# A change to a kernel

A Trainium2 kernel in raw Bass. Each change is traced through the code before it is run; then its result is given, and at the end why.

## The inputs

The reference program's inputs, by name, type and shape:

~~~text
x: float32 [8, 256, 512]
ctx_2048: float32 [8, 256, 512]
L0_attn_Wq: float32 [16, 512, 32]
L0_attn_bq: float32 [16, 32]
L0_attn_Wk: float32 [16, 512, 32]
L0_attn_bk: float32 [16, 32]
L0_attn_Wv: float32 [16, 512, 32]
L0_attn_bv: float32 [16, 32]
L0_attn_Wo: float32 [512, 512]
L0_attn_bo: float32 [512]
L0_xattn_ssm_kernel: float32 [32, 512]
L0_xattn_D: float32 [32]
L0_ffn_router_weight: float32 [8, 512]
L0_ffn_gate_up_proj: float32 [8, 704, 512]
L0_ffn_down_proj: float32 [8, 512, 352]
L0_ffn_sh_gate_w: float32 [1408, 512]
L0_ffn_sh_up_w: float32 [1408, 512]
L0_ffn_sh_down_w: float32 [512, 1408]
L0_ffn_shared_gate_w: float32 [1, 512]
L1_attn_Wq: float32 [512, 512]
L1_attn_bq: float32 [512]
L1_attn_Wk: float32 [512, 128]
L1_attn_bk: float32 [128]
L1_attn_Wv: float32 [512, 128]
L1_attn_bv: float32 [128]
L1_attn_Wo: float32 [512, 512]
L1_attn_bo: float32 [512]
L1_xattn_Wq: float32 [512, 512]
L1_xattn_bq: float32 [512]
L1_xattn_Wk: float32 [512, 512]
L1_xattn_bk: float32 [512]
L1_xattn_Wv: float32 [512, 512]
L1_xattn_bv: float32 [512]
L1_xattn_Wo: float32 [512, 512]
L1_xattn_bo: float32 [512]
L1_ffn_w_gate: float32 [2048, 512]
L1_ffn_w_up: float32 [2048, 512]
L1_ffn_w_down: float32 [512, 2048]
~~~

## The kernel

This version passes the check below. Parts that the changes do not touch are left out, as marked.

~~~python
from contextlib import ExitStack
import numpy as np
import concourse.bass as bass
from concourse import mybir
from concourse.alu_op_type import AluOpType as ALU
F32 = mybir.dt.float32
F32R = mybir.dt.float32r
BF16 = mybir.dt.bfloat16
I32 = mybir.dt.int32
F8 = mybir.dt.float8e4
ACT = mybir.ActivationFunctionType
AX_X = mybir.AxisListType.X
P = 128
B, T, D = 8, 256, 512
NT = T // P
KC = D // P
# ... lines 17 to 21 left out
FI = 2048
# ... lines 23 to 27 left out
class Steps:
# ... lines 29 to 34 left out
    def after(self, k=None):
# ... lines 36 to 38 left out
class Room:
# ... lines 40 to 46 left out
    def sb(self, name, shape, dt):
        return self.ctx.enter_context(self.nc.sbuf_tensor(f"{self.tag}_{name}", shape, dt))
    def ps(self, name, shape, dt):
        return self.ctx.enter_context(self.nc.psum_tensor(f"{self.tag}_{name}", shape, dt))
    def sem(self, name):
        self.sems.append(self.nc.alloc_semaphore(name=f"{self.tag}_{name}"))
# ... lines 53 to 59 left out
class Consts:
    def __init__(self, room):
        self.ident = room.sb("ident", [P, P], F32)
        self.ident16 = room.sb("ident16", [P, P], BF16)
# ... lines 64 to 66 left out
def fill_consts(nc, c):
    with nc.Block() as block:
        @block.gpsimd
        def _(pool):
# ... lines 71 to 79 left out
            nc.gpsimd.tensor_copy(c.ident16[:, :], c.ident[:, :]).then_inc(c.filled, 1)
def wait(eng, sem, count):
    if not isinstance(count, int) or count > 0:
        eng.wait_ge(sem, count)
def attention(nc, c, tag, kind, x_in, x_out, w):
# ... lines 85 to 90 left out
    with ExitStack() as ctx:
        room = Room(nc, ctx, tag)
        sb, sem = room.sb, room.sem
# ... lines 94 to 107 left out
        x_sb = sb("x_sb", [P, NT, D], F32)
# ... lines 109 to 163 left out
        y_ready, y_stored = sem("y_ready"), sem("y_stored")
# ... lines 165 to 181 left out
        class Round:
            def __init__(self, b, units=True, has_next=True, has_prev=True):
# ... lines 184 to 192 left out
                elif not has_prev:
                    self.base, self.base_hi = n, nh
                elif units:
# ... lines 196 to 236 left out
        def _(sp):
            def load(b):
                sp.dma_start(x_sb[:, :, :], batch_of(x_rows, b)).then_inc(x_loaded, 16)
                if cross:
                    wait(sp, c_lo, b)
                    sp.dma_start(c_sb[:, :, :], w["ct"][bass.ds(b, 1)].rearrange("o (k p) t -> p (o k) t", p=P)).then_inc(c_loaded, 16)
            def run(r):
# ... lines 244 to 266 left out
                if r.units:
                    wait(sp, xr_used, r.b)
                    sp.dma_start(xr_sb[:, :, :], batch_of(x_rows, r.b)).then_inc(xr_loaded, 16)
                if r.has_prev:
                    sp.wait_ge(y_ready, r.b)
# ... lines 272 to 275 left out
        def _(pool):
# ... lines 277 to 283 left out
            def run(r):
                if r.units:
                    wait(pool, ring_full, r.b * RING)
# ... lines 287 to 335 left out
        def _(pe):
            pe.wait_ge(zeroed, 1 if gqa else 2)
            def run(r):
# ... lines 339 to 353 left out
                def turn16(out, src):
                    out = out.bitcast(BF16).rearrange("p (k t) -> p k t", t=T)
                    for t in range(NT):
                        for k in range(KC):
                            last = nc.tensor.transpose(out[:, k, t * P:(t + 1) * P], src[:, t, k * P:(k + 1) * P],
                                                       c.ident16[:, :])
# ... lines 360 to 363 left out
                def do(job):
# ... lines 365 to 368 left out
                    wait(pe, job_done, r.count(job) - 1 - held)
                    if what in NEEDS and i < len(NEEDS[what]):
                        pe.wait_ge(job_done, r.count(NEEDS[what][i]))
                    if what == "X":
                        if i == 0:
                            pe.wait_ge(x_loaded, b * 16 + 32)
                        last = transposed(out, i, x_sb)
                    elif what == "OT":
                        pe.wait_ge(ring_done, b * RING)
                        last = transposed(out, i, o_sb)
                    elif what == "V":
# ... lines 380 to 383 left out
                    elif what == "Q":
                        weights("wq")
                        last = project(out, "wq", xT, i)
                    elif what == "KV":
                        weights("wkv")
                        last = project(out[:, 0:2 * KV], "wkv", xT, i)
                    elif what == "Y":
                        weights("wo")
                        last = project(out, "wo", oT, i)
                    elif what == "QK":
# ... lines 394 to 398 left out
                    elif what == "TQ":
                        pe.wait_ge(rotated, (b + 1) * 2 + 1)
                        last = turn16(out, q16[:, :, :])
                    elif what == "TK":
# ... lines 403 to 405 left out
                def scores(n):
# ... lines 407 to 414 left out
                    wait(pe, exp_ready, b * U + n - 1)
# ... lines 416 to 418 left out
                    for a in range(halves):
# ... lines 420 to 425 left out
                        if causal and gqa:
                            nc.tensor.matmul(o, c.ident16[:, :], c.mask4[:, 0:hh, 2 * P - ks:2 * P],
                                             start=True, stop=False)
                        for i, (ql, kr) in enumerate(passes):
                            last = nc.tensor.matmul(o, ql[:, g, q], kr[:, g, a * hh:(a + 1) * hh, 0:ks],
                                                    start=not (causal and gqa) and i == 0, stop=i == len(passes) - 1)
                            if causal and not gqa and i == 0:
                                nc.tensor.matmul(o[:, :, ks - P:ks], c.ident16[:, :], c.mask4[:, 0:hh, P:2 * P],
                                                 start=False, stop=False)
                    last.then_inc(s_full, 1)
                def turn(n, b):
                    pe.wait_ge(exp_ready, b * U + n + 1)
                    for ci, (m, i, blocks) in enumerate(chunks):
# ... lines 439 to 441 left out
                        wait(pe, ring_done, b * RING + at - 1)
# ... lines 443 to 446 left out
                def values(n, b):
# ... lines 448 to 451 left out
                    wait(pe, ring_done, b * RING + at - 1)
# ... lines 453 to 472 left out
                for n in range(U):
# ... lines 474 to 476 left out
                    elif r.has_prev:
# ... lines 478 to 484 left out
                    elif r.has_prev:
# ... lines 486 to 490 left out
        def _(act):
            def run(r):
                b = r.b
                def split_context():
                    act.wait_ge(c_loaded, b * 16 + 32)
                    wait(act, job_full, r.base)
# ... lines 497 to 558 left out
        def _(dve):
            def run(r):
                b = r.b
                def empty(job):
# ... lines 563 to 573 left out
                    elif what == "QK":
                        wait(dve, qk_ready, (b + 1) * NG + i - 1)
# ... lines 576 to 579 left out
                    elif what == "V":
                        wait(dve, v_last_ready, b + 1)
                        last = nc.vector.tensor_tensor(v_new[:, i, :], ps, bv_row[:, :], ALU.add)
                    elif what == "Q":
                        last = nc.vector.tensor_tensor(q_sb[:, i, :], ps, bq_row[:, :], ALU.add)
                    elif what == "KV":
                        wait(dve, v_last_ready, b + 1)
                        for dst, n in ((k_sb, slice(0, KV)), (v_new, slice(KV, 2 * KV))):
                            last = nc.vector.tensor_tensor(dst[:, i, :], ps[:, n], bkv_row[:, n], ALU.add)
                    elif what == "TQ":
                        last = nc.vector.tensor_copy(qT[:, :, :], ps.bitcast(BF16).rearrange("p (k t) -> p k t", t=T))
                    elif what == "TK":
# ... lines 592 to 597 left out
                    elif what == "Y":
# ... lines 599 to 645 left out
                def normalise(n, b):
                    g, tt = units[n]
                    nc.vector.reciprocal(rsum[:, n % 2, :], rowsum[:, n % 4, :]).then_inc(inverted, 1)
                    dve.wait_ge(inverted, b * U + n + 1)
                    at = ring.index(("out", n, 0))
                    dve.wait_ge(ring_full, b * RING + at + 1)
                    o = ring_ps[:, at % 2, 0:P].rearrange("p (h d) -> p h d", d=DH)
                    dst = o_sb[:, tt, g * P:(g + 1) * P].rearrange("p (h d) -> p h d", d=DH)
                    rs = rsum[:, n % 2, :].unsqueeze(2).to_broadcast([P, HG, DH])
                    nc.vector.scalar_tensor_tensor(dst, o, out_scale, rs, ALU.mult, ALU.mult).then_inc(ring_done, 1)
                def layernorm(stage_of):
# ... lines 657 to 663 left out
                    elif stage_of == 1:
# ... lines 665 to 669 left out
                    elif stage_of == 2:
                        dve.wait_ge(mean_ready, b)
                        nc.vector.tensor_scalar(veps[:, :], mv[:, :, 1], LN_EPS, None, ALU.add).then_inc(var_ready, 1)
                    elif stage_of == 3:
                        dve.wait_ge(rstd_ready, b)
                        wait(dve, y_stored, 16 * b - 16)
# ... lines 676 to 678 left out
                        last.then_inc(y_ready, 1)
                if not r.units:
                    if r.has_prev:
                        normalise(U - 2, b - 1)
                        copy_turned(U - 1, b - 1)
                        normalise(U - 1, b - 1)
# ... lines 685 to 715 left out
                for n in range(U):
                    row_max(n)
                    if n >= 2:
                        normalise(n - 2, b)
                    elif r.has_prev:
                        normalise(U + n - 2, b - 1)
# ... lines 722 to 724 left out
                    elif r.has_prev:
                        copy_turned(U - 1, b - 1)
                    empty(JOBS_T[n])
                    if gqa and r.has_next:
                        if n == 4:
                            times_cos(0)
                        elif n == 5:
                            times_cos(1)
                            rotate(0)
                        elif n == 6:
# ... lines 735 to 738 left out
LC = D // P
# ... lines 740 to 743 left out
def convolution(nc, c, tag, x_in, x_out, kernels, gains, keys, sorted_x, sorted_y):
    with ExitStack() as outer:
        room = Room(nc, outer, tag)
        sb, sem = room.sb, room.sem
        x_sb = sb("x_sb", [P, B * NT, D], F32)
# ... lines 749 to 751 left out
        N = B * NT
        with ExitStack() as ctx:
            room = Room(nc, ctx, tag + "a")
            t_ps = room.ps("t_ps", [P, 2, LC, P], F32)
# ... lines 756 to 760 left out
            def _(sp):
                for u in range(2):
                    sp.dma_start(x_sb[:, u * NT:(u + 1) * NT, :], x_batches[u]).then_inc(x_loaded[u], 16)
                with sp.Fori(1, B // 2) as i:
                    for u in range(2):
                        b = i * 2 + u
                        sp.wait_ge(x_loaded[u], i * 16)
                        sp.dma_start(x_sb[:, bass.ds(b * NT, NT), :],
                                     x_batches[bass.ds(b, 1)].rearrange("o p t d -> (o p) t d")).then_inc(x_loaded[u], 16)
            @block.tensor
            def _(pe):
                for n in range(N):
# ... lines 773 to 775 left out
                    for k in range(LC):
                        last = nc.tensor.transpose(t_ps[:, n % 2, k, :], x_sb[:, n, k * P:(k + 1) * P], c.ident[:, :])
                    last.then_inc(turned, 1)
            @block.vector
            def _(dve):
                dve.sem_inc(copied, 2)
                with dve.Fori(0, N // 2) as i:
                    for u in range(2):
# ... lines 784 to 786 left out
                        nc.vector.tensor_scalar(dst, t_ps[:, u, :, :], 1.0, None, ALU.mult).then_inc(copied, 1)
# ... lines 788 to 947 left out
        with ExitStack() as ctx:
# ... lines 949 to 957 left out
            t_ps = room.ps("t_ps", [P, 2, D], F32)
# ... lines 959 to 961 left out
            y_ready, idle = sem("y_ready"), sem("idle")
            block = ctx.enter_context(nc.Block())
            @block.sync
            def _(sp):
                def store(i, u):
                    n = i * 2 + u
                    sp.wait_ge(y_ready, n + 3)
# ... lines 969 to 989 left out
            def _(pe):
                with pe.Fori(0, N // 2) as i:
                    for u in range(2):
# ... lines 993 to 995 left out
                        for k in range(LC):
                            last = nc.tensor.transpose(t_ps[:, u, k * P:(k + 1) * P], o_sb[:, u, k, :], c.ident[:, :])
# ... lines 998 to 1005 left out
            def _(dve):
                dve.sem_inc(summed, 2)
                dve.sem_inc(y_ready, 2)
                def statistics(i, u):
                    n = i * 2 + u
                    dve.wait_ge(turned, n + 3)
                    dve.wait_ge(y_ready, n + 1)
                    x = x_sb[:, bass.ds(n, 1), :].rearrange("p o d -> p (o d)")
                    nc.vector.tensor_tensor(r_sb[:, u, :], t_ps[:, u, :], x, ALU.add).then_inc(summed, 1)
# ... lines 1015 to 1021 left out
                def normalise(i, u):
                    n = i * 2 + u
                    dve.wait_ge(rstd_ready, n + 1)
                    dve.wait_ge(y_stored[u], i * 16 + 16)
                    nc.vector.tensor_scalar(y_sb[:, u, :], r_sb[:, u, :], mv[:, u, 0:1], rstd[:, u, :],
                                            ALU.subtract, ALU.mult).then_inc(y_ready, 1)
                statistics(0, 0)
                with dve.Fori(0, N // 2 - 1) as i:
                    for u in range(2):
                        statistics(i + u, 1 - u)
                        normalise(i, u)
                statistics(N // 2 - 1, 1)
                normalise(N // 2 - 1, 0)
                normalise(N // 2 - 1, 1)
# ... lines 1036 to 1048 left out
class Mlp:
    def __init__(self, nc, room, c, chunks):
        self.nc, self.c, self.F = nc, c, chunks
        sb, ps, sem = room.sb, room.ps, room.sem
        self.x_sb = sb("x_sb", [P, UT, D], F32)
# ... lines 1054 to 1058 left out
        self.t_ps = ps("t_ps", [P, KC, ROWS], F32)
# ... lines 1060 to 1067 left out
        last = f - 3 if f >= 3 else max(x for x in range(self.F) if x % 3 == f) - self.F
        eng.wait_ge(sem, s * self.F + last + 1 + 3)
    def turn(self, pe, s):
        pe.wait_ge(self.x_in, s * 16 + 16)
        pe.wait_ge(self.xT_lo, s + 1)
        for t in range(UT):
            for k in range(KC):
                last = self.nc.tensor.transpose(self.t_ps[:, k, t * P:(t + 1) * P], self.x_sb[:, t, k * P:(k + 1) * P],
# ... lines 1076 to 1087 left out
    def down(self, pe, s, f, w):
        r = f % 3
        if f == 0:
            pe.wait_ge(self.o_used, s + 1)
        pe.wait_ge(self.h_lo, s * self.F + f + 4)
        for t in range(UT):
            last = mm3(self.nc, self.o_ps[:, t, :], [x[:, r, t * P:(t + 1) * P] for x in self.h],
                       [x[:, f, :] for x in w], f == 0, f == self.F - 1)
        last.then_inc(self.h_used, 1)
    def output_full(self, dve, s):
        dve.wait_ge(self.h_used, s * self.F + self.F + 3)
    def split_x_hi(self, act, s):
        act.wait_ge(self.turned, s + 1)
        self.nc.scalar.activation(self.xT[0][:, :, :], self.t_ps[:, :, :], ACT.Copy).then_inc(self.xT_hi, 1)
# ... lines 1102 to 1109 left out
    def split_x_lo(self, dve, s):
        dve.wait_ge(self.xT_hi, s + 1)
        self.nc.vector.tensor_tensor(self.xT[1][:, :, :], self.t_ps[:, :, :], self.xT[0][:, :, :].bitcast(F32),
# ... lines 1113 to 1122 left out
class MxWeights:
    def __init__(self, nc, room, weights, out, per):
        sb, sem = room.sb, room.sem
# ... lines 1126 to 1155 left out
    STEPS = 7
# ... lines 1157 to 1190 left out
def moe(nc, c, tag, x_in, x_out, w, sorted_x, sorted_y, shared_sum, mx_weights, mx_quantised):
    with ExitStack() as outer:
# ... lines 1193 to 1200 left out
        with ExitStack() as ctx:
# ... lines 1202 to 1204 left out
            x_sb = sb("x_sb", [P, 2, D], F32)
# ... lines 1206 to 1211 left out
            before = sb("before", [P, P], BF16)
# ... lines 1213 to 1221 left out
            t_ps = ps("t_ps", [P, 2, KC, P], F32)
# ... lines 1223 to 1232 left out
            def _(sp):
                sp.dma_start(router[:, :, :], w["router"].rearrange("p (k e) -> p k e", k=KC)).then_inc(router_in, 16)
                with sp.Fori(0, TILES // 2) as i:
                    for u in range(2):
                        n = i * 2 + u
                        sp.wait_ge(turned, n + 1)
                        sp.dma_start(x_sb[:, u, :], x_rows[bass.ds(n, 1)].rearrange("o p d -> (o p) d")).then_inc(x_loaded[u], 16)
            @block.gpsimd
            def _(pool):
                nc.gpsimd.memset(ones[:, :], 1.0).then_inc(consts, 1)
                nc.gpsimd.memset(before[:, :], 1.0).then_inc(consts, 1)
# ... lines 1244 to 1246 left out
                nc.gpsimd.affine_select(out=before[:, :], in_=before[:, :], compare_op=ALU.is_gt, fill=0.0, base=0,
                                        pattern=[[1, P]], channel_multiplier=-1).then_inc(consts, 1)
            @block.scalar
            def _(act):
                act.sem_inc(turned, 2)
                act.sem_inc(copied, 2)
                with act.Fori(0, TILES // 2) as i:
                    for u in range(2):
# ... lines 1255 to 1257 left out
                        nc.scalar.activation(xT[:, u], t_ps[:, u], ACT.Copy).then_inc(copied, 1)
# ... lines 1259 to 1261 left out
            def _(pe):
                pe.sem_inc(scored, 2)
                pe.wait_ge(router_in, 16)
                def turn(i, u):
# ... lines 1266 to 1268 left out
                    for k in range(KC):
                        last = nc.tensor.transpose(t_ps[:, u, k, :], x_sb[:, u, k * P:(k + 1) * P], c.ident[:, :])
# ... lines 1271 to 1292 left out
                nc.tensor.matmul(r_ps[:, 0:TILES * E], before[:, :], flat, start=False, stop=True, skip_group_check=True)
# ... lines 1294 to 1297 left out
            def _(dve):
# ... lines 1299 to 1308 left out
                def step(ins):
                    st.done(ins)
                    st.after()
# ... lines 1312 to 1349 left out
        with ExitStack() as ctx:
# ... lines 1351 to 1373 left out
            def _(sp):
                def load(s):
                    sp.wait_ge(m.turned, s)
                    sp.dma_start(m.x_sb[:, :, :], xu[bass.ds(s, 1)].rearrange("o p t d -> (o p) t d")).then_inc(m.x_in, 16)
                sp.dma_start(m.x_sb[:, :, :], xu[0]).then_inc(m.x_in, 16)
# ... lines 1379 to 1404 left out
                sp.dma_start(m.x_sb[:, :, :], xu[0]).then_inc(m.x_in, 16)
# ... lines 1406 to 1412 left out
            def _(pool):
# ... lines 1414 to 1428 left out
                def steps(i, fresh):
                    assert NU == TILES // 2
                    for j in range(quant.PER):
                        if j % (quant.PER // 2) == 0:
                            send(i, j // (quant.PER // 2), fresh)
                        quant.round(pool, i, j)
                steps(0, True)
                with pool.Fori(1, NU) as i:
                    steps(i, False)
# ... lines 1438 to 1440 left out
            def _(pe):
                m.turn(pe, 0)
                with pe.Fori(0, NU) as s:
                    for f in range(SC):
                        pe.wait_ge(w_lo, f + 3)
                        m.up(pe, s, f, wu)
                        if f >= 2:
                            m.down(pe, s, f - 2, wd)
                    m.turn(pe, s + 1)
                    m.down(pe, s, SC - 2, wd)
                    m.down(pe, s, SC - 1, wd)
# ... lines 1452 to 1518 left out
        with ExitStack() as ctx:
# ... lines 1520 to 1552 left out
            def _(sp):
                def load(s):
                    sp.wait_ge(m.turned, s)
                    sp.dma_start(m.x_sb[:, :, :], xu[bass.ds(s, 1)].rearrange("o p t d -> (o p) t d")).then_inc(m.x_in, 16)
                sp.dma_start(m.x_sb[:, :, :], xu[0]).then_inc(m.x_in, 16)
# ... lines 1558 to 1599 left out
            def _(pe):
                m.turn(pe, 0)
                def unit(s, u):
# ... lines 1603 to 1605 left out
                    for f in range(EC):
                        m.down(pe, s, f, wd[u])
# ... lines 1608 to 1654 left out
        with ExitStack() as ctx:
            room = Room(nc, ctx, tag + "g")
            sb, sem = room.sb, room.sem
            R = 4
            x_sb = sb("x_sb", [P, R, D], F32)
# ... lines 1660 to 1669 left out
            y_ready = sem("y_ready")
# ... lines 1671 to 1677 left out
            def _(sp):
                def load(i, u):
                    n = i * R + u
                    sp.wait_ge(y_ready, n + 1)
                    sp.dma_start(x_sb[:, u, :], s_rows[bass.ds(n, 1)].rearrange("o p d -> (o p) d")).then_inc(x_loaded[u], 16)
                def store(i, u):
                    n = i * R + u
                    sp.wait_ge(y_ready, n + R + 1)
# ... lines 1686 to 1698 left out
            def _(pool):
                def gather(i, u):
                    n = i * R + u
                    pool.wait_ge(y_ready, n + 1)
# ... lines 1703 to 1711 left out
                def root(n, u):
                    pool.wait_ge(var_ready, n + 1)
                    nc.gpsimd.tensor_tensor(rstd[:, u, :], veps[:, u, :], c.half[:, 0:1], ALU.pow).then_inc(rstd_ready, 1)
                for u in range(R):
                    gather(0, u)
                with pool.Fori(0, N // R - 1) as i:
                    for u in range(R):
                        root(i * R + u, u)
                        gather(i + 1, u)
                for u in range(R):
                    root(N - R + u, u)
            @block.vector
            def _(dve):
                STEPS = 4
                def add(i, u):
# ... lines 1727 to 1732 left out
                    for a in range(2):
                        wt = weight[a][:, bass.ds(n, 1)]
                        step(1 + a, nc.vector.scalar_tensor_tensor(x_sb[:, u, :], e_sb[a][:, u, :], wt, x_sb[:, u, :],
                                                                   ALU.mult, ALU.add))
                    step(3, nc.vector.bn_stats(stats[:, :], x_sb[:, u, :]))
# ... lines 1738 to 1740 left out
                def normalise(i, u):
                    dve.wait_ge(rstd_ready, i * R + u + 1)
                    dve.wait_ge(y_stored[u], i * 16 + 16)
                    nc.vector.tensor_scalar(y_sb[:, u, :], x_sb[:, u, :], mv[:, u, 0:1], rstd[:, u, :],
                                            ALU.subtract, ALU.mult).then_inc(y_ready, 1)
                dve.sem_inc(y_ready, R)
                add(0, 0)
                with dve.Fori(0, N // R - 1) as i:
                    for u in range(R):
                        add(i + (u + 1) // R, (u + 1) % R)
                        normalise(i, u)
                for u in range(R):
                    if u + 1 < R:
                        add(N // R - 1, u + 1)
                    normalise(N // R - 1, u)
def moe_layout(a):
# ... lines 1757 to 1760 left out
    def downs(down, chunks):
        wide = np.zeros((D, chunks * P), np.float32)
        wide[:, :down.shape[1]] = down
        return wide.reshape(D, chunks, P).transpose(2, 1, 0)
    shared = np.concatenate([pairs(a["L0_ffn_sh_gate_w"], a["L0_ffn_sh_up_w"], SC), downs(a["L0_ffn_sh_down_w"], SC)], 2)
    inner = a["L0_ffn_down_proj"].shape[2]
    gu, dn = a["L0_ffn_gate_up_proj"], a["L0_ffn_down_proj"]
    experts = np.stack([np.concatenate([pairs(gu[e, :inner], gu[e, inner:], EC).reshape(P, -1),
# ... lines 1769 to 1772 left out
def mx_ffn(nc, c, tag, x_in, x_out, weights):
    WB = 4
    NJ = FI // 512
    N = B * NT
    with ExitStack() as outer:
        wT = Room(nc, outer, tag).sb("wT", [P, NW, KC, P], BF16)
        with ExitStack() as ctx:
# ... lines 1780 to 1782 left out
            t_ps = room.ps("t_ps", [P, 2, WB, KC * P], BF16)
# ... lines 1784 to 1787 left out
            w_tiles = weights.rearrange("(n t) p i -> n p t i", t=WB)
            STEPS = NW // WB
            @block.sync
            def _(sp):
                sp.sem_inc(turned, 2)
                with sp.Fori(0, STEPS // 2) as i:
                    for u in range(2):
                        n = i * 2 + u
                        sp.wait_ge(turned, n + 1)
                        sp.dma_start(w16[:, u], w_tiles[bass.ds(n, 1)].rearrange("o p t i -> (o p) t i")).then_inc(w_in[u], 16)
            @block.tensor
            def _(pe):
                pe.sem_inc(copied[0], 1)
                pe.sem_inc(copied[1], 1)
                with pe.Fori(0, STEPS // 2) as i:
                    for u in range(2):
                        pe.wait_ge(w_in[u], i * 16 + 16)
                        pe.wait_ge(copied[u], i + 1)
                        for t in range(WB):
                            for k in range(KC):
                                last = nc.tensor.transpose(t_ps[:, u, t, k * P:(k + 1) * P], w16[:, u, t, k * P:(k + 1) * P],
                                                           c.ident16[:, :])
                        last.then_inc(turned, 1)
            def into_wT(n, u):
                return (wT[:, bass.ds(n * WB, WB)].rearrange("p t k o -> p (t k o)"), t_ps[:, u].rearrange("p t i -> p (t i)"))
            @block.scalar
            def _(act):
                with act.Fori(0, STEPS // 2) as i:
                    act.wait_ge(turned, i * 2 + 3)
                    act.sem_inc(apart, 1)
                    nc.scalar.activation(*into_wT(i * 2, 0), ACT.Copy).then_inc(copied[0], 1)
            @block.vector
            def _(dve):
                with dve.Fori(0, STEPS // 2) as i:
                    dve.wait_ge(turned, i * 2 + 4)
                    nc.vector.tensor_scalar(*into_wT(i * 2 + 1, 1), 1.0, None, ALU.mult).then_inc(copied[1], 1)
        with ExitStack() as ctx:
            room = Room(nc, ctx, tag + "f")
            sb, sem = room.sb, room.sem
            x_sb = sb("x_sb", [P, 2, D], F32)
            res_sb = sb("res_sb", [P, 2, D], F32)
            xq = sb("xq", [P, D], BF16)
            xqT = sb("xqT", [P, 2, KC, P], BF16)
            g_sb = sb("g_sb", [P, 2, 512], F32)
# ... lines 1832 to 1838 stand in the diff
            inverse = sb("inverse", [P, 3, NB], F32)
            r_sb = sb("r_sb", [P, D], F32)
            y_sb = sb("y_sb", [P, D], F32)
            stats = sb("stats", [P, 6], F32)
            mv = sb("mv", [P, 2], F32)
            veps = sb("veps", [P, 1], F32)
            rstd = sb("rstd", [P, 1], F32)
            gu_ps = room.ps("gu_ps", [P, 2, 2, 512], F32)
            t_ps = room.ps("t_ps", [P, 2, 1024], BF16)
            x_ps = room.ps("x_ps", [P, 1024], BF16)
            d_ps = room.ps("d_ps", [P, 512], F32)
            x_in_sem = [sem(f"x_loaded{u}") for u in range(2)]
            res_in = [sem(f"res_in{u}") for u in range(2)]
            x_quant, x_turned, x_copied = sem("x_quant"), sem("x_turned"), sem("x_copied")
            gu_full, gated, inner_ready = sem("gu_full"), sem("gated"), sem("inner_ready")
            i_quant, i_turned, i_copied = sem("i_quant"), sem("i_turned"), sem("i_copied")
            down_step, summed = sem("down_step"), sem("summed")
            var_ready, rstd_ready, y_ready, y_stored = sem("var_ready"), sem("rstd_ready"), sem("y_ready"), sem("y_stored")
            STEPS = ("topped", "masked", "scaled", "inverted", "divided", "clamped")
            i_step, x_step = {k: sem(f"i_{k}") for k in STEPS}, {k: sem(f"x_{k}") for k in STEPS}
            measured, averaged, idle = sem("measured"), sem("averaged"), sem("idle")
            block = ctx.enter_context(nc.Block())
            x_rows = x_in.rearrange("(n p) d -> n p d", p=P)
            y_rows = x_out.rearrange("(n p) d -> n p d", p=P)
            @block.sync
            def _(sp):
                def load(i, u):
                    n = i * 2 + u
                    sp.wait_ge(x_quant, n + 1)
                    sp.dma_start(x_sb[:, u, :], x_rows[bass.ds(n, 1)].rearrange("o p d -> (o p) d")).then_inc(x_in_sem[u], 16)
                def load_residual(i, u):
                    n = i * 2 + u
                    sp.wait_ge(summed, n + 1)
                    sp.dma_start(res_sb[:, u, :], x_rows[bass.ds(n, 1)].rearrange("o p d -> (o p) d")).then_inc(res_in[u], 16)
                def store(n):
                    sp.wait_ge(y_ready, n + 1)
                    sp.dma_start(y_rows[bass.ds(n, 1)].rearrange("o p d -> (o p) d"), y_sb[:, :]).then_inc(y_stored, 16)
                def steps(i, stores=True, loads=True):
                    for u in range(2):
                        if loads:
                            load(i + 1, u)
                        if stores:
                            store(i * 2 + u - 2)
                        if loads or u == 0:
                            load_residual(i + u, 1 - u)
                sp.sem_inc(y_stored, 16)
                load(0, 0)
                load(0, 1)
                load_residual(0, 0)
                steps(0, stores=False)
                with sp.Fori(1, N // 2 - 1) as i:
                    steps(i)
                steps(N // 2 - 1, loads=False)
                store(N - 2)
                store(N - 1)
                sp.wait_ge(y_stored, N * 16 + 16)
            @block.gpsimd
            def _(pool):
                def divide(src, a, sems, s):
                    pool.wait_ge(sems["inverted"], s + 1)
# ... lines 1899 to 1923 stand in the diff
                def turn_x(n, u):
                    pe.wait_ge(x_quant, n + 3)
                    pe.wait_ge(x_copied, n + 1)
                    for k in range(KC):
                        last = nc.tensor.transpose(x_ps[:, k * P:(k + 1) * P], xq[:, k * P:(k + 1) * P], c.ident16[:, :])
                    last.then_inc(x_turned, 1)
                def gate_up(n, u, j):
                    s = n * NJ + j
                    if j == 0:
                        pe.wait_ge(x_copied, n + 2)
                    pe.wait_ge(inner_ready, s + 1)
                    for a in range(2):
                        for k in range(KC):
                            w = wT[:, 16 * a + 4 * j:16 * a + 4 * j + 4, k, :]
                            last = nc.tensor.matmul(gu_ps[:, j % 2, a, :].rearrange("p (t o) -> p t o", o=P),
                                                    xqT[:, u, k, :], w, start=k == 0, stop=k == KC - 1)
                    last.then_inc(gu_full, 1)
                def turn_i(n, j):
                    s = n * NJ + j
# ... lines 1943 to 1949 stand in the diff
                    pe.wait_ge(i_copied, s + 3)
                    if j == 0:
                        pe.wait_ge(summed, n + 2)
                    for k in range(KC):
                        w = wT[:, 32:48, k, :].rearrange("p (r q) o -> p r q o", q=NJ)[:, :, j, :]
                        last = nc.tensor.matmul(d_ps[:, :].rearrange("p (r o) -> p r o", o=P), iqT[:, j % 2, k, :], w,
                                                start=j == 0 and k == 0, stop=j == NJ - 1 and k == KC - 1)
                    last.then_inc(down_step, 1)
                def steps(n, u, before, after):
                    for j in range(NJ):
# ... lines 1960 to 1973 stand in the diff
                with pe.Fori(1, N // 2 - 1) as i:
                    steps(i * 2, 0, True, True)
                    steps(i * 2 + 1, 1, True, True)
# ... lines 1977 to 1987 stand in the diff
                act.sem_inc(i_copied, 2)
                act.sem_inc(down_step, 2)
                def copy_x(n, u):
                    act.wait_ge(x_turned, n + 1)
                    nc.scalar.activation(xqT[:, u].rearrange("p k t -> p (k t)"), x_ps[:, 0:512], ACT.Copy).then_inc(x_copied, 1)
                def silu(n, j):
                    s = n * NJ + j
                    act.wait_ge(gu_full, s + 1)
                    act.wait_ge(inner_ready, s + 1)
                    nc.scalar.activation(g_sb[:, j % 2, :], gu_ps[:, j % 2, 0, :], ACT.Silu).then_inc(gated, 1)
                def copy_i(n, j):
                    s = n * NJ + j
                    act.wait_ge(i_turned, s + 1)
                    act.wait_ge(down_step, s + 1)
                    nc.scalar.activation(iqT[:, j % 2].rearrange("p k t -> p (k t)"), t_ps[:, j % 2, 0:512], ACT.Copy).then_inc(i_copied, 1)
                def steps(n, u, before, after):
                    for j in range(NJ):
# ... lines 2005 to 2014 stand in the diff
                with act.Fori(1, N // 2 - 1) as i:
                    steps(i * 2, 0, True, True)
# ... lines 2017 to 2024 stand in the diff
                dve.sem_inc(x_quant, 2)
                dve.sem_inc(inner_ready, 2)
                def find_top(src, a, sems, s):
                    nc.vector.tensor_reduce(top[:, a, :], src.rearrange("p (b e) -> p b e", e=MXB), AX_X, ALU.max,
                                            apply_absolute_value=True).then_inc(sems["topped"], 1)
                def mask(a, sems, s):
                    dve.wait_ge(sems["topped"], s + 1)
                    nc.vector.tensor_scalar(top[:, a, :].bitcast(I32), top[:, a, :].bitcast(I32), EXPONENT, None,
                                            ALU.bitwise_and).then_inc(sems["masked"], 1)
                def make_scale(a, sems, s):
                    dve.wait_ge(sems["masked"], s + 1)
                    nc.vector.tensor_scalar(scale[:, a, :], top[:, a, :], TINY, 16.0, ALU.max, ALU.mult).then_inc(sems["scaled"], 1)
                def invert(a, sems, s):
                    dve.wait_ge(sems["scaled"], s + 1)
                    nc.vector.reciprocal(inverse[:, a, :], scale[:, a, :]).then_inc(sems["inverted"], 1)
                def clamp(a, sems, s):
                    dve.wait_ge(sems["divided"], s + 1)
                    dve.sem_inc(idle, 1)
                    nc.vector.tensor_scalar(q8[:, a, :], fine[:, a, :], 7.5 / 64, -7.5 / 64, ALU.min, ALU.max,
                                            saturate=False).then_inc(sems["clamped"], 1)
                def rescale(a, sems, s, dst, done):
                    dve.wait_ge(sems["clamped"], s + 1)
                    dve.sem_inc(idle, 1)
                    wide = scale[:, a, :].rearrange("p (b o) -> p b o", o=1).to_broadcast([P, NB, MXB])
                    nc.vector.tensor_tensor(dst.rearrange("p (b e) -> p b e", e=MXB),
                                            q8[:, a, :].rearrange("p (b e) -> p b e", e=MXB), wide, ALU.mult).then_inc(done, 1)
# ... lines 2051 to 2059 stand in the diff
                    rescale(2, x_step, n, xq[:, :], x_quant)
                def add_residual(n, i, u):
                    dve.wait_ge(res_in[u], i * 16 + 16)
                    dve.wait_ge(down_step, n * NJ + NJ + 2)
                    nc.vector.tensor_tensor(r_sb[:, :], d_ps[:, :], res_sb[:, u, :], ALU.add).then_inc(summed, 1)
                def measure(n):
                    dve.wait_ge(summed, n + 3)
                    nc.vector.bn_stats(stats[:, :], r_sb[:, :]).then_inc(measured, 1)
                def average(n):
                    dve.wait_ge(measured, n + 1)
                    dve.sem_inc(idle, 1)
                    nc.vector.bn_aggr(mv[:, :], stats[:, :]).then_inc(averaged, 1)
                def add_eps(n):
                    dve.wait_ge(averaged, n + 1)
                    nc.vector.tensor_scalar(veps[:, :], mv[:, 1:2], LN_EPS, None, ALU.add).then_inc(var_ready, 1)
                def normalise(n):
                    dve.wait_ge(rstd_ready, n + 1)
                    dve.wait_ge(y_stored, n * 16 + 16)
                    nc.vector.tensor_scalar(y_sb[:, :], r_sb[:, :], mv[:, 0:1], rstd[:, :],
                                            ALU.subtract, ALU.mult).then_inc(y_ready, 1)
                def steps(n, i, u, before=True, twice_before=True, after=True):
                    x_next = (2, x_step, n + 1)
                    for j in range(NJ):
                        chunk, s = (j % 2, i_step, n * NJ + j), n * NJ + j
                        dve.wait_ge(gated, s + 1)
                        nc.vector.tensor_tensor(inner[:, j % 2, :], g_sb[:, j % 2, :], gu_ps[:, j % 2, 1, :],
                                                ALU.mult).then_inc(inner_ready, 1)
                        last = (n, j - 1) if j else (n - 1, NJ - 1)
                        if j or before:
                            clamp_chunk(*last)
                        dve.wait_ge(inner_ready, s + 3)
                        find_top(inner[:, j % 2, :], *chunk)
                        if j or before:
                            rescale_chunk(*last)
                        mask(*chunk)
                        if j == 0 and after:
                            dve.wait_ge(x_in_sem[1 - u], (i + u) * 16 + 16)
                            find_top(x_sb[:, 1 - u, :], *x_next)
                        if j == 1 and after:
# ... lines 2099 to 2122 stand in the diff
                mask(*x_first)
                make_scale(*x_first)
                invert(*x_first)
                clamp(*x_first)
                rescale_x(0)
                steps(0, 0, 0, before=False, twice_before=False)
                steps(1, 0, 1, twice_before=False)
                with dve.Fori(1, N // 2 - 1) as i:
                    steps(i * 2, i, 0)
                    steps(i * 2 + 1, i, 1)
# ... lines 2133 to 2140 stand in the diff
                add_eps(N - 1)
                normalise(N - 1)
def mx_layout(a):
    down = a["L1_ffn_w_down"].reshape(KC, P, FI // 512, 512).transpose(0, 2, 1, 3).reshape(-1, P, 512)
    return {"weights": np.concatenate([a["L1_ffn_w_gate"].reshape(-1, P, D), a["L1_ffn_w_up"].reshape(-1, P, D), down])}
def attention_layout(kind, a):
    if kind == "mha":
        w = {f"w{n}": np.transpose(a[f"L0_attn_W{n}"], (1, 0, 2)).reshape(D, D) for n in "qkv"}
        w |= {f"b{n}": a[f"L0_attn_b{n}"].reshape(-1) for n in "qkvo"}
        return w | {"wo": a["L0_attn_Wo"]}
    if kind == "cross":
        w = {f"w{n}": a[f"L1_xattn_W{n}"].T for n in "qkvo"}
        w |= {f"b{n}": a[f"L1_xattn_b{n}"] for n in "qkvo"}
        return w | {"ct": np.transpose(a["ctx_2048"], (0, 2, 1))}
    def halves(v, heads):
        v = v.reshape(v.shape[:-1] + (heads, DH // 2, 2))
        return np.swapaxes(v, -1, -2).reshape(v.shape[:-3] + (heads * DH,))
    freqs = (10000.0 ** -(np.arange(0, D, 2, dtype=np.float32) / np.float32(D))).astype(np.float32)[:DH // 2]
    angles = np.outer(np.arange(T, dtype=np.float32), freqs)
    return {
        "wq": halves(a["L1_attn_Wq"], H), "bq": halves(a["L1_attn_bq"], H),
        "wkv": np.concatenate([halves(a["L1_attn_Wk"], NG), a["L1_attn_Wv"]], 1),
        "bkv": np.concatenate([halves(a["L1_attn_bk"], NG), a["L1_attn_bv"]]),
        "wo": a["L1_attn_Wo"], "bo": a["L1_attn_bo"],
        "cos": np.cos(angles).astype(np.float32), "sin": np.sin(angles).astype(np.float32),
    }
def build(nc, dram, out):
    with ExitStack() as ctx:
        c = Consts(Room(nc, ctx, "const"))
        fill_consts(nc, c)
        scratch = lambda name, rows: nc.dram_tensor(name, (rows, D), F32, kind="Internal").ap()
        x = [dram["x"]] + [scratch(f"x{n}", TOKENS) for n in range(1, 6)] + [out]
        part = lambda prefix: {n[len(prefix):]: a for n, a in dram.items() if n.startswith(prefix)}
        mx_quantised = nc.dram_tensor("mx_quantised", (NW, P, D), BF16, kind="Internal").ap()
        attention(nc, c, "mha", "mha", x[0], x[1], part("mha_"))
        sorted_x, sorted_y = scratch("sorted_x", SORTED), scratch("sorted_y", SORTED)
        convolution(nc, c, "conv", x[1], x[2], **part("conv_"), sorted_x=sorted_x, sorted_y=sorted_y)
        moe(nc, c, "moe", x[2], x[3], part("moe_"), sorted_x, sorted_y, scratch("shared_sum", TOKENS),
            dram["mx_weights"], mx_quantised)
        attention(nc, c, "gqa", "gqa", x[3], x[4], part("gqa_"))
        attention(nc, c, "cross", "cross", x[4], x[5], part("cross_"))
        mx_ffn(nc, c, "mx", x[5], x[6], mx_quantised)
def kernel(**inputs):
# ... lines 2184 to 2199 left out
~~~

## The check

Each version is built for the chip and then run in the instruction-level simulator with its race detector on. The run must end, and the outputs must be finite and agree with the reference within bounds. A version can fail by a data race, a semaphore race, a deadlock, NaN or inf, wrong values, a read of memory that it has not written, or a refusal by the build. The simulator fills memory that was never written with NaN and refuses most reads of bytes that still belong to an earlier tile. The race detector takes semaphore waits and drains, with what follows from them, as order. Queue order serves between TensorE's matmuls and transposes, except in the row-tile case below; on another engine it does not order a compute instruction's write after an earlier compute instruction's read, whatever the distance. It also counts as data races, when nothing orders them, two engines on one PSUM bank and 32-partition quadrant, reads included; two matmuls from different row tiles of one tiling mode into one bank and quadrant; and two Pool instructions in which different Q7 cores both read or both write the same 16 partitions, the cores being counted from each operand's start partition. A wait on an engine's compute instruction covers its earlier compute instructions. Most reads of SBUF or PSUM bytes last written under another tensor's name are refused, padding included.

## Change 1, to the kernel above

~~~diff
--- before.py
+++ after.py
@@ -1832,7 +1832,7 @@
             inner = sb("inner", [P, 2, 512], F32)
             fine = sb("fine", [P, 3, 512], F32)
             q8 = sb("q8", [P, 3, 512], F8)
-            iq = sb("iq", [P, 2, 512], BF16)
+            iq = sb("iq", [P, NJ, 512], BF16)
             iqT = sb("iqT", [P, 2, KC, P], BF16)
             top = sb("top", [P, 3, NB], F32)
             scale = sb("scale", [P, 3, NB], F32)
@@ -1899,25 +1899,25 @@
                     wide = inverse[:, a, :].rearrange("p (b o) -> p b o", o=1).to_broadcast([P, NB, MXB])
                     nc.gpsimd.tensor_tensor(fine[:, a, :].rearrange("p (b e) -> p b e", e=MXB),
                                             src.rearrange("p (b e) -> p b e", e=MXB), wide, ALU.mult).then_inc(sems["divided"], 1)
-                def steps(n, u, before=True, after=True):
-                    divide(inner[:, 0, :], 0, i_step, n * NJ)
-                    if after:
-                        divide(x_sb[:, 1 - u, :], 2, x_step, n + 1)
-                    for j in range(1, NJ):
+                def steps(n, u, twice_before=True, after=True):
+                    for j in range(NJ):
                         divide(inner[:, j % 2, :], j % 2, i_step, n * NJ + j)
-                    if before:
-                        root(n - 1)
+                        if j == 0 and after:
+                            divide(x_sb[:, 1 - u, :], 2, x_step, n + 1)
+                        if j == 1 and twice_before:
+                            root(n - 2)
                 def root(n):
                     pool.wait_ge(var_ready, n + 1)
                     nc.gpsimd.tensor_tensor(rstd[:, :], veps[:, :], c.half[:, 0:1], ALU.pow).then_inc(rstd_ready, 1)
                 divide(x_sb[:, 0, :], 2, x_step, 0)
-                steps(0, 0, before=False)
-                steps(1, 1)
+                steps(0, 0, twice_before=False)
+                steps(1, 1, twice_before=False)
                 with pool.Fori(1, N // 2 - 1) as i:
                     steps(i * 2, 0)
                     steps(i * 2 + 1, 1)
                 steps(N - 2, 0)
                 steps(N - 1, 1, after=False)
+                root(N - 2)
                 root(N - 1)
             @block.tensor
             def _(pe):
@@ -1943,7 +1943,7 @@
                     pe.wait_ge(i_quant, s + 1)
                     pe.wait_ge(i_copied, s + 1)
                     for k in range(KC):
-                        last = nc.tensor.transpose(t_ps[:, j % 2, k * P:(k + 1) * P], iq[:, j % 2, k * P:(k + 1) * P], c.ident16[:, :])
+                        last = nc.tensor.transpose(t_ps[:, j % 2, k * P:(k + 1) * P], iq[:, j, k * P:(k + 1) * P], c.ident16[:, :])
                     last.then_inc(i_turned, 1)
                 def down(n, u, j):
                     s = n * NJ + j
@@ -1960,14 +1960,12 @@
                         gate_up(n, u, j)
                         if j == 3 and after:
                             turn_x(n + 1, 1 - u)
-                        if j >= 2:
-                            turn_i(n, j - 2)
+                        if j == 3:
+                            turn_i(n, 0)
                         elif before:
-                            turn_i(n - 1, j + 2)
-                        if j >= 3:
-                            down(n, u, j - 3)
-                        elif before:
-                            down(n - 1, 1 - u, j + 1)
+                            turn_i(n - 1, j + 1)
+                        if before:
+                            down(n - 1, 1 - u, j)
                 turn_x(0, 0)
                 steps(0, 0, False, True)
                 steps(1, 1, True, True)
@@ -1977,11 +1975,10 @@
                 steps(N - 2, 0, True, True)
                 steps(N - 1, 1, True, False)
                 n = N - 1
-                turn_i(n, 2)
-                down(n, 1, 1)
-                turn_i(n, 3)
-                down(n, 1, 2)
-                down(n, 1, 3)
+                for j in range(1, NJ):
+                    turn_i(n, j)
+                    down(n, 1, j - 1)
+                down(n, 1, NJ - 1)
             @block.scalar
             def _(act):
                 act.sem_inc(x_copied, 1)
@@ -2005,10 +2002,10 @@
                         silu(n, j)
                         if j == 3 and after:
                             copy_x(n + 1, 1 - u)
-                        if j >= 2:
-                            copy_i(n, j - 2)
+                        if j == 3:
+                            copy_i(n, 0)
                         elif before:
-                            copy_i(n - 1, j + 2)
+                            copy_i(n - 1, j + 1)
                 copy_x(0, 0)
                 steps(0, 0, False, True)
                 steps(1, 1, True, True)
@@ -2017,8 +2014,8 @@
                     steps(i * 2 + 1, 1, True, True)
                 steps(N - 2, 0, True, True)
                 steps(N - 1, 1, True, False)
-                copy_i(N - 1, 2)
-                copy_i(N - 1, 3)
+                for j in range(1, NJ):
+                    copy_i(N - 1, j)
             @block.vector
             def _(dve):
                 dve.sem_inc(summed, 2)
@@ -2051,9 +2048,9 @@
                 def clamp_chunk(n, j):
                     clamp(j % 2, i_step, n * NJ + j)
                 def rescale_chunk(n, j):
-                    wait(dve, i_copied, n * NJ + j + 1)
+                    wait(dve, i_copied, n * NJ + j - 1)
                     dve.sem_inc(idle, 1)
-                    rescale(j % 2, i_step, n * NJ + j, iq[:, j % 2, :], i_quant)
+                    rescale(j % 2, i_step, n * NJ + j, iq[:, j, :], i_quant)
                 def rescale_x(n):
                     wait(dve, x_turned, n)
                     dve.sem_inc(idle, 1)
@@ -2099,24 +2096,24 @@
                             invert(*x_next)
                         if j == 2 and after:
                             clamp(*x_next)
-                        if j == 3 and before:
-                            measure(n - 1)
+                        if j == 3 and twice_before:
+                            normalise(n - 2)
                         make_scale(*chunk)
                         if j == 0 and after:
                             mask(*x_next)
                         if j == 1 and twice_before:
-                            normalise(n - 2)
+                            average(n - 2)
                         if j == 2 and after:
                             rescale_x(n + 1)
-                        if j == 3 and before:
-                            average(n - 1)
                         invert(*chunk)
                         if j == 0 and after:
                             make_scale(*x_next)
-                        if j == 2 and before:
+                        if j == 0 and twice_before:
+                            measure(n - 2)
+                        if j == 1 and twice_before:
+                            add_eps(n - 2)
+                        if j == 3 and before:
                             add_residual(n - 1, i + u - 1, 1 - u)
-                        if j == 3 and before:
-                            add_eps(n - 1)
                 x_first = (2, x_step, 0)
                 dve.wait_ge(x_in_sem[0], 16)
                 find_top(x_sb[:, 0, :], *x_first)
@@ -2133,8 +2130,12 @@
                 steps(N - 2, N // 2 - 1, 0)
                 steps(N - 1, N // 2 - 1, 1, after=False)
                 clamp_chunk(N - 1, NJ - 1)
+                measure(N - 2)
+                rescale_chunk(N - 1, NJ - 1)
+                average(N - 2)
+                add_eps(N - 2)
                 normalise(N - 2)
-                rescale_chunk(N - 1, NJ - 1)
+                dve.wait_ge(y_ready, N - 1)
                 add_residual(N - 1, N // 2 - 1, 1)
                 measure(N - 1)
                 average(N - 1)
~~~

### Trace

Step 1. The diff in order.
- `iq` goes from `[P, 2, 512]` to `[P, NJ, 512]` BF16, adding 2048 bytes per partition.
- Pool `steps` is one loop over j. `root(n - 2)` sits after the j=1 divide, and `root(N - 2)` joins the tail (`rstd`, `veps`, `var_ready`, `rstd_ready`).
- `turn_i` reads `iq[:, j, ...]`.
- PE `steps`: `turn_i(n, 0)` at j=3, else `turn_i(n - 1, j + 1)`; `down(n - 1, 1 - u, j)` at every j; new tail (banks of `t_ps`, `d_ps`).
- ACT `copy_i` follows the same pattern, with a tail for j=1..3 (`iqT`, `i_copied`, `down_step`).
- `rescale_chunk` waits for `n * NJ + j - 1` and writes `iq[:, j, :]`.
- DVE: measure(n-2) at j=0, average and add_eps(n-2) at j=1, normalise(n-2) then add_residual(n-1) at j=3 (`r_sb`, `stats`, `mv`, `veps`).
- DVE tail: measure, average, add_eps and normalise for N-2, then `dve.wait_ge(y_ready, N - 1)`.

Below N=16, NJ=4, s=4n+j; (n,j) names a step or a chunk.

Step 2. Space and names. `wT` takes 49152 bytes and the other printed tiles of this part roughly 40 KiB more, so 2 KiB matters little. `NJ` is defined at the top of `mx_ffn`, and Pool's `root` is defined before `steps` is called.

Step 3. Does the looser wait protect `iq`? Slot j is reused after four chunks. `act.sem_inc(i_copied, 2)` starts the count at 2, so `i_copied >= s-1` means s-3 copies, chunks 0..s-4. copy_i(s-4) waited `i_turned >= s-3`, so the PE's read of that slot is over. Chunks 0 and 1 give -1 and 0, which `wait` skips; chunks 2 and 3 are met by the initial 2; chunk 4 waits for 3, one copy, the one needed. The tail chunk 63 waits for 62, copies 0..59, exact.

Step 4. Is `iq` written before it is read? turn_i waits `i_quant >= s+1`, and rescales run in s order, each filling all 512 columns of slot j. The index agrees on both sides.

Step 5. Two-slot `t_ps` and `iqT`. turn_i(s) waits `i_copied >= s+1`: copies through s-2, so its bank is free. copy_i(s) waits `down_step >= s+1`, again with initial 2: downs through s-2, so `iqT[:, s % 2]` is free. down(s) waits `i_copied >= s+3`: copy s is done. Turn, copy and down each stay in s order: turn and copy take (0,0) at step (0,3), (0,1) at (1,0), and so on. Writer and reader of a bank are therefore ordered, as the Trainium skill's PSUM page asks per bank and quadrant.

Step 6. Does PE, ACT or DVE block in a ring? Middle trip n=4.
- PE (4,0): turn_i(3,1) needs the rescale done at DVE (3,2); down(3,0) needs copy (3,0) from ACT (3,3) and `summed >= 5`, which is add_residual(2) at DVE (3,3).
- PE (4,2): turn_i(3,3) needs the rescale at DVE (4,0), which needs copy (2,3) from ACT (3,2).
- PE (4,3): turn_x(5) needs rescale_x(5) from DVE (4,2), turn_i(4,0) the rescale from DVE (4,1), and down(3,3) copy (3,3) from ACT (4,2).
- DVE (4,3): add_residual(3) needs `down_step >= 18`, 16 downs plus 2, the last at PE (4,3). Nothing on PE before that needs the end of DVE (4,3).

Rescales (4,0), (4,1) and (4,2) need copies from ACT (3,3), (4,0) and (4,1), all earlier. No ring.

Step 7. Pool's new order. At n=4 it runs divide(4,0), the divide of x(5), divide(4,1), root(2). The x divide needs the x invert at DVE (4,1), which only follows clamp (4,0), satisfied by the first divide. root(2) waits `var_ready >= 3`, add_eps(2) at the end of DVE (4,1). DVE (4,2) clamps chunk (4,1), divided before root. normalise(2) at DVE (4,3) waits `rstd_ready >= 3`. Roots 0..13 come from n=2..15, then 14 and 15, one per add_eps.

Step 8. `r_sb` is a single buffer. At j=3 normalise(n-2) reads it, and shortly after add_residual(n-1) overwrites it. Queue order on DVE does not order a write after a read. Between them stand `make_scale(*chunk)` and `invert(*chunk)`, and invert begins with `dve.wait_ge(sems["scaled"], s + 1)`. make_scale is issued after normalise and is exactly the (s+1)th increment of that semaphore, so the wait covers normalise. At n=1 there is no normalise and nothing to protect. In the tail no make_scale stands between normalise(14) and add_residual(15), but `dve.wait_ge(y_ready, N - 1)` asks for 15: `y_ready` starts at 0 and normalise(14) is its fifteenth increment.

Step 9. The other single buffers. measure(n-2) waits `summed >= n+1`: 2 plus the n-1 residuals through n-2, exact. add_residual(n-1) comes three steps later, with many waits on later DVE instructions between. average waits `measured`. Its overwrite of `mv` at (n,1) follows normalise(n-3) at (n-1,3), covered by that step's `scaled` wait. `veps`: root(n-3) has finished, since normalise(n-3) waited `rstd_ready`. `rstd`: root(n-2) waits on add_eps(n-2), issued after normalise(n-3), so that read is covered too. `stats` is rewritten one whole n after average read it.

Step 10. `d_ps`. down(n,0) waits `summed >= n+2`, which includes add_residual(n-1). For n=15 that is 17: 2 plus 15 residuals, the last at DVE (15,3).

Step 11. SP, whose code is unchanged. At its step n: load(n+2) needs rescale_x(n); store(n-2) needs normalise(n-2), now at DVE (n,3); load_residual(n+1) needs add_residual(n-1), also (n,3). load(n+2) is needed only at DVE (n+1,0), and SP leaves step n-1 after DVE (n-1,3). normalise(n-2) waits for store(n-3), which follows normalise(n-3) at (n-1,3). No cycle. Residual 15 is loaded once `summed` is 16, from DVE (14,3).

Step 12. Tails. ACT copy (15,1) needs 62, 60 downs, through (14,3). PE: turn_i(15,1), down(15,0), turn_i(15,2), down(15,1) with 62 copies, turn_i(15,3) after the DVE tail's rescale (63), down(15,2), down(15,3). copy (15,3) needs 62 downs, through (15,1). The DVE tail rescales before waiting on root(14), and add_residual(15) waits for 66, which is 64 downs plus 2. Every count is reachable.

Step 13. Removed blocks. The old residual at j=2 and its followers took their own waits along. `scale`, `q8`, `fine` and `inverse` keep their `scaled`, `clamped`, `divided` and `inverted` waits, so none leaned on the old `i_copied` count.

Step 14. Weighing. No fault was found. The riskiest new access is add_residual's write of `r_sb` close behind normalise's read; invert's `scaled` wait closes it in the loop and the `y_ready` wait in the tail. Forecast: the version passes.

Verdict before the run: it passes the check (chance of passing: 90 in 100).

### Result

The version passed the check.

## Why change 1 passed

A near version failed with a data race:

~~~text
RaceCondition: Single-core race (core 0)
WRITE(mxf_r_sb) without proper synchronization with prior op READ(mxf_r_sb) which is DVE instruction #3965, but this WRITE is only synchronized with DVE instructions through #3964.
[cut]
~~~

From that version to this one:

~~~diff
--- before.py
+++ after.py
@@ -2136,4 +2136,5 @@
                 add_eps(N - 2)
                 normalise(N - 2)
+                dve.wait_ge(y_ready, N - 1)
                 add_residual(N - 1, N // 2 - 1, 1)
                 measure(N - 1)
~~~

The tightest place is the single buffer `r_sb`. `normalise(N - 2)` reads it, and the tail's next Vector operation, `add_residual(N - 1, N // 2 - 1, 1)`, overwrites it. The added `dve.wait_ge(y_ready, N - 1)` asks for 15 increments, and `normalise(14)` supplies the fifteenth, so the read is over before the write.

The near version lacks only that line. Its message says that the write of `mxf_r_sb` follows a read by DVE instruction #3965 and is synchronized only through #3964. Likely #3965 is `normalise(N - 2)` and #3964 `add_eps(N - 2)`: the chain `var_ready`, Pool's `root`, `rstd_ready` orders everything up to that addition. The waits inside `add_residual`, on `res_in` and `down_step`, say nothing about the normalise.

Within the loop the same pair is separated by `make_scale(*chunk)` and `invert(*chunk)`. The latter's `dve.wait_ge(sems["scaled"], s + 1)` needs an increment issued after the normalise, so it covers the read.

The deciding rule is the check's: queue order on this engine does not order a write after an earlier read. The message shows it applied. What the chip would do with the near version is not run.

The trace in hindsight. The forecast was right. Step 8 decided it: it named the read and write of `r_sb`, the loop's `scaled` wait and the tail's `y_ready` wait with the value 15, the line whose absence fails in the near version.

Step 9 is false where it says `stats` "is rewritten one whole n after average read it". `average(n - 2)` runs at step (n,1) and `measure(n - 1)` at (n+1,0), three steps later. The order still holds: that measure waits `summed >= n + 2`, whose last increment is `add_residual(n - 1)` at (n,3), issued after the average.

The other counts hold when recounted, among them 62 for chunk 63 and 66 for the last residual. The pass settles the doubts over the looser `i_copied` wait and over a ring of waits, in the simulator.

To carry over. When a reordering puts a write of a single buffer behind a read on the same Vector queue, look for a wait whose last increment comes from that read or from a later compute instruction of that engine. Check the unrolled tail separately, since the loop's intervening waits may be absent there.
